# A change to a kernel

A Trainium2 kernel in raw Bass. Each change is traced through the code before it is run; then its result is given, and at the end why.

## The inputs

The reference program's inputs, by name, type and shape:

~~~text
x: float32 [16, 3, 256, 256]
txt: float32 [16, 512, 256]
L0_attn_Wq: float32 [256, 256]
L0_attn_Wk: float32 [256, 256]
L0_attn_Wv: float32 [256, 256]
L0_attn_Wo: float32 [256, 256]
L0_ffn_w_gate: float32 [704, 256]
L0_ffn_w_up: float32 [704, 256]
L0_ffn_w_down: float32 [256, 704]
~~~

## The kernel

This version passes the check below. Parts that the changes do not touch are left out, as marked.

~~~python
from contextlib import ExitStack
import concourse.bass as bass
from concourse import mybir
F32 = mybir.dt.float32
F16 = mybir.dt.float16
BF16 = mybir.dt.bfloat16
U16 = mybir.dt.uint16
U32 = mybir.dt.uint32
ALU = mybir.AluOpType
ACT = mybir.ActivationFunctionType
AX = mybir.AxisListType
P = 128
TILES = 6
PAIRS = TILES // 2
D = 256
KT = D // P
S = TILES * P
IMG_TOKENS = 2 * P
CH = 3
ROWS = 4
PADW = D + 2
INNER = 704
HALF = INNER // 2
KC = 6
CHUNKS = [c * P for c in range(KC - 1)] + [INNER - P]
OVERLAP = KC * P - INNER
BLK = 16
PBLK = 2 * D // BLK
FBLK = INNER // BLK
WROWS = 88
WGRP = INNER // WROWS
EPS = 1e-5
SCALE = 4.0
GRID_MAX = 6.0
SCALE_MIN = 1e-12
TIE_DOWN = 1.0 + 2.0 ** -22
MAGIC = 96.0
EXP_HI = 0x7F80
EXP_BITS = 0x7F800000
TINY = 1e-30
SIZE_DOWN = 2.0 ** -12
PREP = [1, 2, 0]
def early_fusion_kernel(nc, x, txt, Wq, Wk, Wv, Wo, w_gate, w_up, w_down, out):
    B = x.shape[0]
    N = B * PAIRS
    with ExitStack() as ctx:
        def sb(name, shape, dt=F32):
            return ctx.enter_context(nc.sbuf_tensor(name, shape, dt))
        def ps(name, shape):
            return ctx.enter_context(nc.psum_tensor(name, shape, F32))
        def sem(name):
            return ctx.enter_context(nc.semaphore(name))
# ... lines 53 to 95 left out
        qk = sb("qk", [P, 2, KT, D], F16)
        vw = sb("vw", [P, 2, KT, D], F16)
        gT = sb("gT", [P, 2, KT, INNER], F16)
        uT = sb("uT", [P, 2, KT, INNER], F16)
        dT = sb("dT", [P, 2, KC, D], F16)
        w_size = sb("w_size", [P, 5, 2])
        neg_qk = sb("neg_qk", [P, 1])
        wmax = sb("wmax", [P, 2])
        diag = sb("diag", [P, P])
        w_in = sb("w_in", [P, 4, KT, D])
        stage = sb("stage", [P, 4, KT * D])
        wT = stage[:, 0:3].rearrange("p a (k n) -> p a k n", k=KT)
        wprod = stage[:, 3]
        wbuf = w_in[:, :].rearrange("p a k n -> p (a k n)")
        wr = stage[:, :].rearrange("p a n -> p (a n)").bitcast(BF16).rearrange("p (a n) -> p a n", a=2)
# ... lines 111 to 113 left out
        turn = ps("turn", [P, 2, 512])
        rows = ps("rows", [P, 2, 512])
        energy_flat = energy[:, :, :].rearrange("p a b -> p (a b)")[:, 0:S]
        turn_flat = turn[:, :, :].rearrange("p a b -> p (a b)")[:, 0:S]
        attn_w_loaded = sem("attn_w_loaded")
        ffn_w_loaded = sem("ffn_w_loaded")
# ... lines 120 to 122 left out
        consts_ready = sem("consts_ready")
        zeros_ready = sem("zeros_ready")
        w_turned = sem("w_turned")
        w_hi = sem("w_hi")
        w_lo = sem("w_lo")
        w_product = sem("w_product")
        w_copied = sem("w_copied")
        w_diag = sem("w_diag")
        w_spread = sem("w_spread")
        w_scaled = sem("w_scaled")
        w_arg = sem("w_arg")
        w_rounded = sem("w_rounded")
        w_quantised = sem("w_quantised")
# ... lines 136 to 153 left out
        xn_lo = sem("xn_lo")
# ... lines 155 to 166 left out
        prob_lo = sem("prob_lo")
# ... lines 168 to 174 left out
        pair_quantised = sem("pair_quantised")
# ... lines 176 to 187 left out
        hq_rest = sem("hq_rest")
        hq_lo = sem("hq_lo")
# ... lines 190 to 192 left out
        vec_step = sem("vec_step")
        def there(J, off, n=N):
            return not isinstance(J, int) or 0 <= J + off < n
        def has_batch(b):
            return not isinstance(b, int) or 0 <= b < B
        FIRST = -5
        LOOP0 = PAIRS * 2
        TURNS = (N - 4 - LOOP0) // (PAIRS * 2)
        LOOP1 = LOOP0 + TURNS * PAIRS * 2
        END = N + 5
        def run(eng, slot, between=None, around=None):
            for J in range(FIRST, LOOP0):
                slot(J, J // PAIRS, J % PAIRS, J // PAIRS % 2)
                if between and 0 <= J < 3:
                    between(J)
            with eng.Fori(0, TURNS) as turn_no:
                if around:
                    around(turn_no)
                for k in range(2 * PAIRS):
                    slot(turn_no * (2 * PAIRS) + (LOOP0 + k), turn_no * 2 + (LOOP0 + k) // PAIRS,
                         (LOOP0 + k) % PAIRS, (LOOP0 + k) // PAIRS % 2)
            if around:
                around(None)
            for J in range(LOOP1, END):
                slot(J, J // PAIRS, J % PAIRS, J // PAIRS % 2)
        def batch_of(b, j, off):
            return b + (j + off) // PAIRS, (j + off) // PAIRS % 2
        WEIGHTS = ((WROWS, WGRP * D), (WROWS, WGRP * D), (P, KT * INNER))
        TURN_A = 3
        block = ctx.enter_context(nc.Block())
        @block.sync
        def _(sp):
            def load_image(b):
                xr = x[b].rearrange("c (p r) w -> p c r w", r=2)
                sp.dma_start(img[:, :, 1:3, :].rearrange("p c r w -> p c (r w)"),
                             xr.rearrange("p c r w -> p c (r w)")).then_inc(img_loaded, 16)
                sp.dma_start(img[1:P, :, 0, :], xr[0:P - 1, :, 1, :]).then_inc(img_loaded, 16)
                sp.dma_start(img[0:P - 1, :, 3, :], xr[1:P, :, 0, :]).then_inc(img_loaded, 16)
            sp.wait_ge(zeros_ready, 1)
            load_image(0)
            for n, w in enumerate((Wq, Wk, Wv, Wo)):
                sp.dma_start(w_in[:, n], w.rearrange("(k p) n -> p k n", p=P)).then_inc(attn_w_loaded, 16)
            def load_ffn_weight(n):
                w = (w_gate, w_up, w_down)[n]
                parts, cols = WEIGHTS[n]
                if n:
                    sp.wait_ge(w_turned, TURN_A + n * KT)
                sp.dma_start(wbuf[0:parts, 0:cols].rearrange("p (g k) -> p g k", k=w.shape[1]),
                             w.rearrange("(g p) k -> p g k", p=parts)).then_inc(ffn_w_loaded, 16)
            def slot(J, b, j, par):
                if isinstance(J, int) and J == -2:
                    sp.wait_ge(w_product, 2)
                    load_ffn_weight(0)
                part = (j + 1) % PAIRS
                if part < 2 and there(J, 4):
                    bt, dp = batch_of(b, j, 4)
                    if there(J, 1):
                        sp.wait_ge(ln1_var, J + 1 + 1)
                    if there(J, -1):
                        sp.wait_ge(attn_taken, 2 * (J - 1) + 2)
                    sp.dma_start(h[:, (par + dp) % 2, 2 + 2 * part:4 + 2 * part, :],
                                 txt[bt].rearrange("(p r) d -> p r d", p=P)[:, 2 * part:2 * part + 2, :])\
                        .then_inc(text_loaded[part], 16)
                if j == 0 and has_batch(b + 2):
                    sp.wait_ge(vdiff_ready, b + 2)
                    sp.wait_ge(vsum_ready, b + 2)
                    sp.wait_ge(smooth_ready, b + 2)
                    load_image(b + 2)
                if there(J, -4):
                    bo, _ = batch_of(b, j, -4)
                    q = (j - 4) % PAIRS
                    sp.wait_ge(down_taken, 2 * (J - 4) + 2)
                    dst = out[bo][0:IMG_TOKENS].rearrange("(p r) d -> p r d", p=P) if q == 0 else \
                        out[bo][IMG_TOKENS:S].rearrange("(p r) d -> p r d", p=P)[:, 2 * q - 2:2 * q, :]
                    sp.dma_start(dst, res[:, q]).then_inc(out_stored[q], 16)
            run(sp, slot, lambda J: load_ffn_weight(J + 1) if J < 2 else None)
            for q in range(PAIRS):
                sp.wait_ge(out_stored[q], 16 * B)
        @block.gpsimd
        def _(pool):
            nc.gpsimd.memset(ident[:], 0.0).then_inc(pool_step, 1)
            pool.wait_ge(pool_step, 1)
            nc.gpsimd.affine_select(out=ident[:], in_=ident[:], compare_op=ALU.not_equal, fill=1.0, base=0,
                                    pattern=[[-1, P]], channel_multiplier=1).then_inc(pool_step, 1)
            nc.gpsimd.memset(half_pow[:], -0.5)
            nc.gpsimd.memset(ones[:], 1.0)
            pool.wait_ge(pool_step, 2)
            nc.gpsimd.tensor_scalar(neg_ident[:], ident[:], -1.0, 0.0, ALU.mult, ALU.add).then_inc(consts_ready, 1)
            def times_blocks(o, a, s):
                n = s.shape[-1]
                return nc.gpsimd.tensor_tensor(o.rearrange("p (n k) -> p n k", k=BLK),
                                               a.rearrange("p (n k) -> p n k", k=BLK),
                                               s.unsqueeze(2).broadcast_to([o.shape[0], n, BLK]), ALU.mult)
            def ffn_weight(n):
                parts, cols = WEIGHTS[n]
                w, s = wbuf[0:parts, 0:cols], wscale[0:parts, :, 0:cols // BLK]
                pool.wait_ge(w_scaled, n + 1)
                times_blocks(w, w, s[:, 3]).then_inc(w_arg, 1)
                pool.wait_ge(w_rounded, n + 1)
                times_blocks(w, wr[0:parts, 0, 0:cols], s[:, 1]).then_inc(w_quantised, 1)
            def ffn_arg_of(f, t):
                pool.wait_ge(ffn_scaled, 2 * f + t + 1)
                times_blocks(ffn_v[:, t], gated[:, t], ffn_s[:, t, 3]).then_inc(ffn_arg, 1)
            def ffn_value_of(f, t):
                pool.wait_ge(ffn_rounded, 2 * f + t + 1)
                times_blocks(ffn_v[:, t], ffn_r[:, 2], ffn_s[:, t, 4]).then_inc(ffn_quantised, 1)
            def slot(J, b, j, par):
                if there(J, -4):
                    ffn_arg_of(J - 4, 1)
                if j == 1 and has_batch(b + 1):
                    pool.wait_ge(rooted, b + 1 + 1)
                    nc.gpsimd.tensor_tensor(grad[:, 0, 0], grad[:, 0, 0], grad[:, 0, 1], ALU.add)\
                        .then_inc(channel_sum, 1)
                    pool.wait_ge(channel_sum, 2 * (b + 1) + 1)
                    nc.gpsimd.tensor_tensor(grad[:, 0, 0], grad[:, 0, 0], grad[:, 0, 2], ALU.add)\
                        .then_inc(channel_sum, 1)
                if there(J, -4):
                    ffn_value_of(J - 4, 1)
                if there(J, -1):
                    pool.wait_ge(ln2_var, J - 1 + 1)
                    nc.gpsimd.tensor_tensor(rstd2[:], var2[:, 3], half_pow[:], ALU.pow).then_inc(ln2_rstd, 1)
                if there(J, 4):
                    pool.wait_ge(ln1_var, J + 4 + 1)
                    nc.gpsimd.tensor_tensor(rstd[:], var[:, 3], half_pow[:], ALU.pow).then_inc(ln1_rstd, 1)
                if there(J, -1):
                    pool.wait_ge(pair_scaled, J - 1 + 1)
                    times_blocks(pair_v[:], pair_x[:], pair_s[:, 3]).then_inc(pair_arg, 1)
                if j == 1 and has_batch(b + 2):
                    bs = b + 2
                    pool.wait_ge(img_loaded, 48 * bs + 48)
                    if not isinstance(bs, int) or bs > 0:
                        pool.wait_ge(grad_y, bs)
                    else:
                        pool.wait_ge(zeros_ready, 3)
                    nc.gpsimd.tensor_tensor(vsum[:], img[:, :, 0:2, :], img[:, :, 2:4, :], ALU.add)\
                        .then_inc(vsum_ready, 1)
                if j == 2 and has_batch(b + 2):
                    pool.wait_ge(vdiff_ready, b + 2 + 1)
                    nc.gpsimd.tensor_tensor(hsum[:], vdiff[:, :, :, 0:D], vdiff[:, :, :, 2:PADW], ALU.add)\
                        .then_inc(hsum_ready, 1)
                if there(J, -1):
                    pool.wait_ge(pair_rounded, J - 1 + 1)
                    times_blocks(pair_v[:], pair_r[:, 2], pair_s[:, 1]).then_inc(pair_quantised, 1)
                if j == 0 and has_batch(b + 1):
                    pool.wait_ge(squared, 2 * (b + 1) + 2)
                    nc.gpsimd.tensor_tensor(grad[:, 0], grad[:, 0], grad[:, 1], ALU.add).then_inc(square_sum, 1)
                if there(J, -3):
                    ffn_arg_of(J - 3, 0)
                    ffn_value_of(J - 3, 0)
                if j == 1 and has_batch(b + 2):
                    nc.gpsimd.tensor_tensor(vdiff[:, :, :, 1:D + 1], img[:, :, 2:4, :], img[:, :, 0:2, :],
                                            ALU.subtract).then_inc(vdiff_ready, 1)
                if j == 2 and has_batch(b + 2):
                    bs = b + 2
                    pool.wait_ge(smooth_ready, bs + 1)
                    if not isinstance(bs, int) or bs > 0:
                        pool.wait_ge(image_tokens, bs)
                    nc.gpsimd.tensor_tensor(grad[:, 0], smooth[:, :, :, 2:PADW], smooth[:, :, :, 0:D],
                                            ALU.subtract).then_inc(grad_x, 1)
            run(pool, slot, ffn_weight)
        @block.scalar
        def _(act):
            for n in range(TURN_A):
                act.wait_ge(w_turned, n + 1)
                nc.scalar.copy(wT[:, n].rearrange("p k n -> p (k n)"), turn[:, 0, :]).then_inc(w_hi, 1)
            for n in range(2):
                act.wait_ge(w_product, n + 1)
                if n:
                    act.wait_ge(w_lo, 1)
                nc.scalar.copy(wprod, rows[:, n, :]).then_inc(w_copied, 1)
            def ffn_weight(n):
                for k in range(KT):
                    act.wait_ge(w_turned, TURN_A + n * KT + k + 1)
                    if n < 2:
                        nc.scalar.copy((gT, uT)[n][:, 0, k].rearrange("p (a b) -> p a b", a=2),
                                       turn[:, :, 0:HALF]).then_inc(w_hi, 1)
                    else:
                        nc.scalar.copy(dT[:, 0, :, k * P:(k + 1) * P],
                                       turn_flat.rearrange("p (c n) -> p c n", c=KC)).then_inc(w_hi, 1)
            def turned_copy(dst, src, ready, n, done):
                act.wait_ge(ready, n)
                nc.scalar.copy(dst, src).then_inc(done, 1)
            def slot(J, b, j, par):
                def exp(t):
                    act.wait_ge(max_ready, 2 * J + t + 1)
                    nc.scalar.activation(prob[:, t, :], prob[:, t, :], ACT.Exp, bias=negmax[:, t:t + 1], scale=-1.0,
                                         accum_out=rowsum[:, t:t + 1]).then_inc(exp_ready, 1)
                def silu(t, a):
                    f = J - 3
                    act.wait_ge(gate_up_ready, 4 * f + 2 * t + a + 1)
                    if a == 0 and (not isinstance(f, int) or f > 0):
                        act.wait_ge(ffn_arg, 2 * (f - 1) + t + 1)
                    nc.scalar.activation(gated[:, t, a * HALF:(a + 1) * HALF], gu[:, 0, 0:HALF], ACT.Silu,
                                         scale=w_size[:, 2, 0:1]).then_inc(silu_ready, 1)
                def square(g):
                    act.wait_ge(grad_scale, b + 1 + 1)
                    nc.scalar.activation(grad[:, g], grad[:, g], ACT.Square, scale=grad_size[:, 3:4])\
                        .then_inc(squared, 1)
# ... lines 391 to 403 left out
                if j == 0 and has_batch(b + 1):
                    for g, made in enumerate((grad_x, grad_y)):
                        act.wait_ge(made, b + 1 + 1)
                        if g:
                            act.wait_ge(grad_abs, 2 * (b + 1) + 1)
                        nc.scalar.activation(smooth[:, :, :, 1:D + 1], grad[:, g], ACT.Abs, scale=SIZE_DOWN,
                                             accum_out=grad_size[:, g:g + 1]).then_inc(grad_abs, 1)
# ... lines 411 to 413 left out
                    turned_copy(hq[0], turn_flat, hq_turned, 2 * (J - 4) + 2, hq_hi)
                if there(J, -3):
                    silu(0, 0)
                if j == 0 and has_batch(b + 1):
                    square(0)
                if there(J, -4):
                    turned_copy(hq[1], turn_flat, hq_rest, 2 * (J - 4) + 2, hq_lo)
                if there(J, 3):
                    turned_copy(yT[:, dp, 0, :, tok], rows[:, 1, :].rearrange("p (k t) -> p k t", k=KT),
                                y_ready, J + 3 + 1, y_hi)
# ... lines 424 to 442 left out
                if j == 0 and has_batch(b + 1):
                    act.wait_ge(square_sum, b + 1 + 1)
                    nc.scalar.activation(grad[:, 0], grad[:, 0], ACT.Sqrt).then_inc(rooted, 1)
            run(act, slot, ffn_weight)
        @block.tensor
        def _(pe):
            def mm(o, l, r, first, last):
                return nc.tensor.matmul(o, l, r, start=first, stop=last)
            def mm3(o, l, r, first, last):
                mm(o, l[0], r[0], first, False)
                mm(o, l[0], r[1], False, False)
                return mm(o, l[1], r[0], False, last)
            def flip(src, dst, first):
                return nc.tensor.matmul(dst, src, ident[0:src.shape[0], 0:src.shape[0]], start=first, stop=True,
                                        is_transpose=True, skip_group_check=True)
            def flip_row(src, starts):
                for c, s in enumerate(starts):
                    last = flip(src[:, s:s + P], turn_flat[:, c * P:(c + 1) * P], c % 4 == 0)
                return last
            def take_hi(hi):
                for lo_, hi_ in ((0, 512), (512, S)):
                    last = nc.tensor.matmul(turn_flat[:, lo_:hi_], neg_ident[:], hi[:, lo_:hi_], start=False,
                                            stop=True, skip_group_check=True)
                return last
            pe.wait_ge(consts_ready, 1)
            pe.wait_ge(attn_w_loaded, 64)
            for n in range(TURN_A):
                if n:
                    pe.wait_ge(w_hi, n)
                for m in range(KT):
                    for k in range(KT):
                        last = flip(w_in[:, n, k, m * P:(m + 1) * P],
                                    turn[:, 0, (m * KT + k) * P:(m * KT + k + 1) * P], m + k == 0)
                last.then_inc(w_turned, 1)
            pe.wait_ge(w_hi, TURN_A)
            for n, (lhs, rhs) in enumerate(((wT[:, 0], wT[:, 1]), (wT[:, 2], w_in[:, 3]))):
                for k in range(KT):
                    for m in range(KT):
                        last = mm(rows[:, n, k * D:(k + 1) * D], lhs[:, m, k * P:(k + 1) * P], rhs[:, m, :],
                                  m == 0, m == KT - 1)
                last.then_inc(w_product, 1)
            def spread(n, parts):
                pe.wait_ge(w_diag, n + 1)
                mm(turn[:, 0, 0:parts], ones[0:parts, :], diag[0:parts, 0:parts], True, True).then_inc(w_spread, 1)
            spread(0, P)
            spread(1, P)
            pe.wait_ge(w_lo, 2)
            def ffn_weight(n):
                parts, cols = WEIGHTS[n]
                pe.wait_ge(prob_lo, 2 * n + 2)
                spread(2 + n, parts)
                pe.wait_ge(w_quantised, n + 1)
                for k in range(KT):
                    if k:
                        pe.wait_ge(w_lo, 2 + n * KT + k)
                    if n < 2:
                        for g in range(WGRP):
                            last = flip(wbuf[0:parts, g * D + k * P:g * D + (k + 1) * P],
                                        turn[:, g // 4, (g % 4) * WROWS:(g % 4 + 1) * WROWS], g % 4 == 0)
                    else:
                        last = flip_row(wbuf[:, k * INNER:(k + 1) * INNER], CHUNKS)
                    last.then_inc(w_turned, 1)
                pe.wait_ge(w_lo, 2 + (n + 1) * KT)
                if n == 2:
                    pe.wait_ge(zeros_ready, 5)
            def slot(J, b, j, par):
                def energies(t):
                    tile = 2 * j + t
                    if t:
                        pe.wait_ge(max_ready, 2 * J + 1)
                    else:
                        pe.wait_ge(y_lo, J - j + PAIRS)
                        if not isinstance(J, int) or J > 0:
                            pe.wait_ge(max_ready, 2 * J)
                    for bank, (lo_, hi_) in enumerate(((0, 512), (512, S))):
                        for k in range(KT):
                            last = mm3(energy[:, bank, 0:hi_ - lo_],
                                       [yT[:, par, q, k, tile * P:(tile + 1) * P] for q in range(2)],
                                       [xnT[:, par, q, k, lo_:hi_] for q in range(2)], k == 0, k == KT - 1)
                    last.then_inc(energy_ready, 1)
                def turn_prob(t):
                    pe.wait_ge(exp_ready, 2 * J + t + 1)
                    if t:
                        pe.wait_ge(prob_lo, 2 * J + 1)
                    elif there(J, -4):
                        pe.wait_ge(hq_lo, 2 * (J - 4) + 2)
                    flip_row(prob[:, t], range(0, S, P)).then_inc(prob_turned, 1)
                def rest_prob(t):
                    pe.wait_ge(prob_hi, 2 * J + t + 1)
                    take_hi(probT[:, t, 0]).then_inc(prob_rest, 1)
# ... lines 533 to 550 left out
                def turn_hq(f, t):
                    pe.wait_ge(ffn_quantised, 2 * f + t + 1)
                    flip_row(ffn_v[:, t], CHUNKS).then_inc(hq_turned, 1)
                def rest_hq(f, t):
                    pe.wait_ge(hq_hi, 2 * f + t + 1)
                    take_hi(hqT[:, 0].rearrange("p k t -> p (k t)")).then_inc(hq_rest, 1)
                def down(f, t, bank):
                    pe.wait_ge(hq_lo, 2 * f + t + 1)
                    for c in range(KC):
                        last = mm3(rows[:, bank, 0:D], [hqT[:, q, c, :] for q in range(2)],
# ... lines 561 to 573 left out
                if there(J, -2) or there(J, 3):
                    if there(J, -4):
                        pe.wait_ge(hq_lo, 2 * (J - 4) + 1)
                    elif there(J, -1):
                        pe.wait_ge(prob_lo, 2 * (J - 1) + 2)
                if there(J, -2):
                    pe.wait_ge(pair_quantised, J - 2 + 1)
                    for a in range(2):
                        for k in range(KT):
# ... lines 583 to 585 left out
                if there(J, 3):
                    pe.wait_ge(xn_ready, J + 3 + 1)
                    if there(J, 2):
                        pe.wait_ge(xn_lo, J + 3)
                    for k in range(KT):
                        for a in range(2):
# ... lines 592 to 669 left out
                if there(J, -3):
                    gate_up(1, 1)
                    if there(J, 0):
                        pe.wait_ge(prob_lo, 2 * J + 2)
                    elif there(J, -4):
                        pe.wait_ge(hq_lo, 2 * (J - 4) + 2)
                    turn_hq(J - 3, 0)
            run(pe, slot, ffn_weight)
        @block.vector
        def _(dve):
            step = [0, 0, 0]
            def tick(ins):
                ins.then_inc(vec_step, 1)
                step[1] += 1
                return step_now()
            def step_now():
                return step[0] + step[1]
            def settle(mark=None):
                dve.wait_ge(vec_step, step_now() if mark is None else mark)
            def block_max(src, s):
                return tick(nc.vector.tensor_reduce(s, src.rearrange("p (n k) -> p n k", k=BLK), AX.X, ALU.max,
                                                    apply_absolute_value=True))
            def block_scales(s, mark):
                settle(mark)
                down = tick(nc.vector.tensor_scalar(s[:, 2], s[:, 0], TIE_DOWN / GRID_MAX, SCALE_MIN, ALU.mult,
                                                    ALU.max))
                tick(nc.vector.tensor_scalar(s[:, 1], s[:, 0], 1.0 / GRID_MAX, SCALE_MIN, ALU.mult, ALU.max))
                return down
            def upper_half(v, r):
                upper = v.bitcast(U16).rearrange("p (n two) -> p n two", two=2)[:, :, 1]
                return tick(nc.vector.tensor_scalar(r[:, 0].bitcast(U16), upper, 1, None, ALU.bitwise_or))
            def exponent(r, mark):
                settle(mark)
                return tick(nc.vector.tensor_scalar(r[:, 1].bitcast(U16), r[:, 0].bitcast(U16), EXP_HI, None,
                                                    ALU.bitwise_and))
            def rounding_constant(r, mark):
                settle(mark)
                return tick(nc.vector.tensor_scalar(r[:, 1], r[:, 1], 1.0, MAGIC, ALU.max, ALU.mult))
            def add_constant(r, mark):
                settle(mark)
                return tick(nc.vector.tensor_tensor(r[:, 0], r[:, 0], r[:, 1], ALU.add))
            def grid_value(r, mark, into=2):
                settle(mark)
                return nc.vector.tensor_tensor(r[:, into], r[:, 0], r[:, 1], ALU.subtract)
            def lo_part(dst, src, hi, ready, n, done):
                dve.wait_ge(ready, n)
                nc.vector.tensor_tensor(dst, src, hi, ALU.subtract).then_inc(done, 1)
            def size_of(n, parts):
                nc.vector.tensor_scalar(diag[0:parts, 0:parts], ident[0:parts, 0:parts], wmax[0:parts, 0:1], None,
                                        ALU.mult).then_inc(w_diag, 1)
                dve.wait_ge(w_spread, n + 1)
                tick(nc.vector.tensor_reduce(wmax[:, 1:2], turn[:, 0, 0:parts], AX.X, ALU.max))
                settle()
                tick(nc.vector.tensor_scalar(w_size[:, n, 0:1].bitcast(U32), wmax[:, 1:2].bitcast(U32), EXP_BITS,
                                             None, ALU.bitwise_and))
                settle()
                tick(nc.vector.tensor_scalar(w_size[:, n, 0:1], w_size[:, n, 0:1], TINY, None, ALU.max))
                settle()
                tick(nc.vector.reciprocal(w_size[:, n, 1:2], w_size[:, n, 0:1]))
            nc.vector.memset(img[:], 0.0).then_inc(zeros_ready, 1)
            nc.vector.memset(smooth[:], 0.0).then_inc(zeros_ready, 1)
            nc.vector.memset(vdiff[:], 0.0).then_inc(zeros_ready, 1)
            dve.wait_ge(zeros_ready, 3)
            dve.wait_ge(consts_ready, 1)
            for n, w in enumerate((qk, vw)):
                dve.wait_ge(w_copied, n + 1)
                tick(nc.vector.tensor_reduce(wmax[:, 0:1], wprod, AX.X, ALU.max, apply_absolute_value=True))
                settle()
                size_of(n, P)
                settle()
                hi = w[:, 0].rearrange("p k n -> p (k n)")
                tick(nc.vector.tensor_scalar(hi, wprod, w_size[:, n, 1:2], None, ALU.mult))
                settle()
                nc.vector.scalar_tensor_tensor(w[:, 1].rearrange("p k n -> p (k n)"), wprod, w_size[:, n, 1:2],
                                               hi, ALU.mult, ALU.subtract).then_inc(w_lo, 1)
            tick(nc.vector.tensor_scalar(neg_qk[:], w_size[:, 0, 0:1], -SCALE, None, ALU.mult))
            def ffn_weight(n):
                parts, cols = WEIGHTS[n]
                w, s, r = wbuf[0:parts, 0:cols], wscale[0:parts, :, 0:cols // BLK], wr[0:parts, :, 0:cols]
                dve.wait_ge(ffn_w_loaded, 16 * (n + 1))
                mark = block_max(w, s[:, 0])
                settle(mark)
                tick(nc.vector.tensor_reduce(wmax[0:parts, 0:1], s[:, 0], AX.X, ALU.max))
                settle()
                size_of(2 + n, parts)
                block_scales(s, mark)
                settle()
                tick(nc.vector.tensor_scalar(s[:, 1], s[:, 1], w_size[0:parts, 2 + n, 1:2], None, ALU.mult))
                nc.vector.reciprocal(s[:, 3], s[:, 2]).then_inc(w_scaled, 1)
                dve.wait_ge(w_arg, n + 1)
                mark = exponent(r, upper_half(w, r))
                mark = add_constant(r, rounding_constant(r, mark))
                grid_value(r, mark, 0).then_inc(w_rounded, 1)
                for k in range(KT):
                    at = TURN_A + n * KT + k + 1
                    if n < 2:
                        w2 = (gT, uT)[n]
                        lo_part(w2[:, 1, k].rearrange("p (a b) -> p a b", a=2), turn[:, :, 0:HALF],
                                w2[:, 0, k].rearrange("p (a b) -> p a b", a=2), w_hi, at, w_lo)
                    else:
                        lo_part(dT[:, 1, :, k * P:(k + 1) * P], turn_flat.rearrange("p (c n) -> p c n", c=KC),
                                dT[:, 0, :, k * P:(k + 1) * P], w_hi, at, w_lo)
                if n == 2:
                    dve.wait_ge(w_lo, 2 + 3 * KT)
                    for part in range(2):
                        nc.vector.memset(dT[0:OVERLAP, part, KC - 1, :], 0.0).then_inc(zeros_ready, 1)
            def half_moments(st, v, mark):
                settle(mark)
                return (tick(nc.vector.tensor_tensor(v[:, 1], st[:, :, 1], st[:, :, 4], ALU.subtract)),
                        tick(nc.vector.tensor_tensor(v[:, 0], st[:, :, 1], st[:, :, 4], ALU.add)),
                        tick(nc.vector.tensor_tensor(v[:, 2], st[:, :, 2], st[:, :, 5], ALU.add)))
# ... lines 781 to 786 left out
            def sum_squares(v, mark):
                settle(mark)
                return tick(nc.vector.scalar_tensor_tensor(v[:, 2], v[:, 1], D / 4.0, v[:, 2], ALU.mult, ALU.add))
            def var_eps(v, mark, done):
                settle(mark)
                nc.vector.tensor_scalar(v[:, 3], v[:, 2], 1.0 / D, EPS, ALU.mult, ALU.add).then_inc(done, 1)
            def slot(J, b, j, par):
                att, prev, ffn, old = there(J, 0), there(J, -1), there(J, -3), there(J, -4)
# ... lines 795 to 806 left out
                def gate(f, t, a):
                    dve.wait_ge(silu_ready, 4 * f + 2 * t + a + 1)
                    g = gated[:, t, a * HALF:(a + 1) * HALF]
                    nc.vector.scalar_tensor_tensor(g, gu[:, 1, 0:HALF], w_size[:, 3, 0:1], g, ALU.mult, ALU.mult)\
                        .then_inc(gated_ready, 1)
                def hidden_max(f, t):
                    dve.wait_ge(gated_ready, 4 * f + 2 * t + 2)
                    return block_max(gated[:, t], ffn_s[:, t, 0])
# ... lines 815 to 827 left out
                def finish(f, t, bank):
                    q = (j - 4) % PAIRS
                    bf, fp = batch_of(b, j, -4)
                    dve.wait_ge(down_ready, 2 * f + t + 1)
                    if t == 0 and there(J, -7):
                        dve.wait_ge(out_stored[q], 16 * bf)
                    nc.vector.scalar_tensor_tensor(res[:, q, t, :], rows[:, bank, 0:D], down_s[:, t:t + 1],
                                                   h1[:, (par + fp) % 2, 2 * q + t, :], ALU.mult, ALU.add)\
                        .then_inc(down_taken, 1)
# ... lines 837 to 959 left out
                if prev:
                    grid_value(pair_r, mark).then_inc(pair_rounded, 1)
                if later:
                    normalise(1)
# ... lines 964 to 973 left out
                    finish(J - 4, 1, 1)
                if ffn:
                    mark = rounding_constant(ffn_r, mark)
                    mark = add_constant(ffn_r, mark)
                    grid_value(ffn_r, mark).then_inc(ffn_rounded, 1)
                    gate(J - 3, 1, 0)
                if j == 1 and has_batch(b + 2):
                    dve.wait_ge(vsum_ready, b + 2 + 1)
                    nc.vector.scalar_tensor_tensor(smooth[:, :, :, 1:D + 1], img[:, :, 1:3, :], 2.0, vsum[:],
                                                   ALU.mult, ALU.add).then_inc(smooth_ready, 1)
                if j == 2 and has_batch(b + 2):
                    bs = b + 2
# ... lines 986 to 988 left out
                    nc.vector.scalar_tensor_tensor(grad[:, 1], vdiff[:, :, :, 1:D + 1], 2.0, hsum[:],
                                                   ALU.mult, ALU.add).then_inc(grad_y, 1)
                if att:
                    residual(J, 0, 0)
            STEPS_TURN = 304
            def around(turn_no):
                if turn_no is None:
                    print("steps in a turn", step[1])
                    assert step[1] == STEPS_TURN or STEPS_TURN == 0
                    step[0] = step[2] + TURNS * STEPS_TURN
                else:
                    step[2] = step[0] + step[1]
                    step[0] = step[2] + turn_no * STEPS_TURN
                step[1] = 0
            run(dve, slot, ffn_weight, around)
_INS = ['x', 'txt', 'L0_attn_Wq', 'L0_attn_Wk', 'L0_attn_Wv', 'L0_attn_Wo', 'L0_ffn_w_gate', 'L0_ffn_w_up',
        'L0_ffn_w_down']
_OUTS = [((16, 768, 256), 'float32')]
def kernel(**inputs):
# ... lines 1008 to 1013 left out
    for name in _INS:
        a = _np.ascontiguousarray(inputs[name])
        arrays[f"in_{name}_dram"] = a
        args.append(nc.dram_tensor(f"in_{name}_dram", a.shape, _mybir.dt.from_np(a.dtype), kind="ExternalInput").ap())
    for i, (shape, dtype) in enumerate(_OUTS):
        dt = _mybir.dt.from_np(_np.dtype(dtype))
        args.append(nc.dram_tensor(f"out_{i}_dram", shape, dt, kind="ExternalOutput").ap())
# ... lines 1021 to 1024 left out
~~~

## The check

Each version is built for the chip and then run in the instruction-level simulator with its race detector on. The run must end, and the outputs must be finite and agree with the reference within bounds. A version can fail by a data race, a semaphore race, a deadlock, NaN or inf, wrong values, a read of memory that it has not written, or a refusal by the build. The simulator fills memory that was never written with NaN and refuses most reads of bytes that still belong to an earlier tile. The race detector takes semaphore waits and drains, with what follows from them, as order. Queue order serves between TensorE's matmuls and transposes, except in the row-tile case below; on another engine it does not order a compute instruction's write after an earlier compute instruction's read, whatever the distance. It also counts as data races, when nothing orders them, two engines on one PSUM bank and 32-partition quadrant, reads included; two matmuls from different row tiles of one tiling mode into one bank and quadrant; and two Pool instructions in which different Q7 cores both read or both write the same 16 partitions, the cores being counted from each operand's start partition. A wait on an engine's compute instruction covers its earlier compute instructions. Most reads of SBUF or PSUM bytes last written under another tensor's name are refused, padding included.

## Change 1, to the kernel above

~~~diff
--- before.py
+++ after.py
@@ -200,11 +200,14 @@
         TURNS = (N - 4 - LOOP0) // (PAIRS * 2)
         LOOP1 = LOOP0 + TURNS * PAIRS * 2
         END = N + 5
-        def run(eng, slot, between=None, around=None):
+        WEIGHT_STEPS = {-4: [("attention", 0)], -3: [("scale", 0), ("round", 0)], -2: [("turn", 0)],
+                        -1: [("scale", 1), ("round", 1)], 0: [("turn", 1)], 1: [("scale", 2), ("round", 2)],
+                        2: [("turn", 2)]}
+        def run(eng, slot, weight, around=None):
             for J in range(FIRST, LOOP0):
                 slot(J, J // PAIRS, J % PAIRS, J // PAIRS % 2)
-                if between and 0 <= J < 3:
-                    between(J)
+                for what, n in WEIGHT_STEPS.get(J, ()):
+                    weight(what, n)
             with eng.Fori(0, TURNS) as turn_no:
                 if around:
                     around(turn_no)
@@ -240,9 +243,6 @@
                 sp.dma_start(wbuf[0:parts, 0:cols].rearrange("p (g k) -> p g k", k=w.shape[1]),
                              w.rearrange("(g p) k -> p g k", p=parts)).then_inc(ffn_w_loaded, 16)
             def slot(J, b, j, par):
-                if isinstance(J, int) and J == -2:
-                    sp.wait_ge(w_product, 2)
-                    load_ffn_weight(0)
                 part = (j + 1) % PAIRS
                 if part < 2 and there(J, 4):
                     bt, dp = batch_of(b, j, 4)
@@ -265,7 +265,13 @@
                     dst = out[bo][0:IMG_TOKENS].rearrange("(p r) d -> p r d", p=P) if q == 0 else \
                         out[bo][IMG_TOKENS:S].rearrange("(p r) d -> p r d", p=P)[:, 2 * q - 2:2 * q, :]
                     sp.dma_start(dst, res[:, q]).then_inc(out_stored[q], 16)
-            run(sp, slot, lambda J: load_ffn_weight(J + 1) if J < 2 else None)
+            def weight(what, n):
+                if what == "attention":
+                    sp.wait_ge(w_product, 2)
+                    load_ffn_weight(0)
+                elif what == "turn" and n < 2:
+                    load_ffn_weight(n + 1)
+            run(sp, slot, weight)
             for q in range(PAIRS):
                 sp.wait_ge(out_stored[q], 16 * B)
         @block.gpsimd
@@ -283,13 +289,15 @@
                 return nc.gpsimd.tensor_tensor(o.rearrange("p (n k) -> p n k", k=BLK),
                                                a.rearrange("p (n k) -> p n k", k=BLK),
                                                s.unsqueeze(2).broadcast_to([o.shape[0], n, BLK]), ALU.mult)
-            def ffn_weight(n):
+            def weight(what, n):
                 parts, cols = WEIGHTS[n]
                 w, s = wbuf[0:parts, 0:cols], wscale[0:parts, :, 0:cols // BLK]
-                pool.wait_ge(w_scaled, n + 1)
-                times_blocks(w, w, s[:, 3]).then_inc(w_arg, 1)
-                pool.wait_ge(w_rounded, n + 1)
-                times_blocks(w, wr[0:parts, 0, 0:cols], s[:, 1]).then_inc(w_quantised, 1)
+                if what == "scale":
+                    pool.wait_ge(w_scaled, n + 1)
+                    times_blocks(w, w, s[:, 3]).then_inc(w_arg, 1)
+                if what == "round":
+                    pool.wait_ge(w_rounded, n + 1)
+                    times_blocks(w, wr[0:parts, 0, 0:cols], s[:, 1]).then_inc(w_quantised, 1)
             def ffn_arg_of(f, t):
                 pool.wait_ge(ffn_scaled, 2 * f + t + 1)
                 times_blocks(ffn_v[:, t], gated[:, t], ffn_s[:, t, 3]).then_inc(ffn_arg, 1)
@@ -349,26 +357,28 @@
                         pool.wait_ge(image_tokens, bs)
                     nc.gpsimd.tensor_tensor(grad[:, 0], smooth[:, :, :, 2:PADW], smooth[:, :, :, 0:D],
                                             ALU.subtract).then_inc(grad_x, 1)
-            run(pool, slot, ffn_weight)
+            run(pool, slot, weight)
         @block.scalar
         def _(act):
-            for n in range(TURN_A):
-                act.wait_ge(w_turned, n + 1)
-                nc.scalar.copy(wT[:, n].rearrange("p k n -> p (k n)"), turn[:, 0, :]).then_inc(w_hi, 1)
-            for n in range(2):
-                act.wait_ge(w_product, n + 1)
-                if n:
-                    act.wait_ge(w_lo, 1)
-                nc.scalar.copy(wprod, rows[:, n, :]).then_inc(w_copied, 1)
-            def ffn_weight(n):
-                for k in range(KT):
-                    act.wait_ge(w_turned, TURN_A + n * KT + k + 1)
-                    if n < 2:
-                        nc.scalar.copy((gT, uT)[n][:, 0, k].rearrange("p (a b) -> p a b", a=2),
-                                       turn[:, :, 0:HALF]).then_inc(w_hi, 1)
-                    else:
-                        nc.scalar.copy(dT[:, 0, :, k * P:(k + 1) * P],
-                                       turn_flat.rearrange("p (c n) -> p c n", c=KC)).then_inc(w_hi, 1)
+            def weight(what, n):
+                if what == "attention":
+                    for n in range(TURN_A):
+                        act.wait_ge(w_turned, n + 1)
+                        nc.scalar.copy(wT[:, n].rearrange("p k n -> p (k n)"), turn[:, 0, :]).then_inc(w_hi, 1)
+                    for n in range(2):
+                        act.wait_ge(w_product, n + 1)
+                        if n:
+                            act.wait_ge(w_lo, 1)
+                        nc.scalar.copy(wprod, rows[:, n, :]).then_inc(w_copied, 1)
+                if what == "turn":
+                    for k in range(KT):
+                        act.wait_ge(w_turned, TURN_A + n * KT + k + 1)
+                        if n < 2:
+                            nc.scalar.copy((gT, uT)[n][:, 0, k].rearrange("p (a b) -> p a b", a=2),
+                                           turn[:, :, 0:HALF]).then_inc(w_hi, 1)
+                        else:
+                            nc.scalar.copy(dT[:, 0, :, k * P:(k + 1) * P],
+                                           turn_flat.rearrange("p (c n) -> p c n", c=KC)).then_inc(w_hi, 1)
             def turned_copy(dst, src, ready, n, done):
                 act.wait_ge(ready, n)
                 nc.scalar.copy(dst, src).then_inc(done, 1)
@@ -414,10 +424,10 @@
                     turned_copy(hq[0], turn_flat, hq_turned, 2 * (J - 4) + 2, hq_hi)
                 if there(J, -3):
                     silu(0, 0)
+                if there(J, -4):
+                    turned_copy(hq[1], turn_flat, hq_rest, 2 * (J - 4) + 2, hq_lo)
                 if j == 0 and has_batch(b + 1):
                     square(0)
-                if there(J, -4):
-                    turned_copy(hq[1], turn_flat, hq_rest, 2 * (J - 4) + 2, hq_lo)
                 if there(J, 3):
                     turned_copy(yT[:, dp, 0, :, tok], rows[:, 1, :].rearrange("p (k t) -> p k t", k=KT),
                                 y_ready, J + 3 + 1, y_hi)
@@ -443,7 +453,7 @@
                 if j == 0 and has_batch(b + 1):
                     act.wait_ge(square_sum, b + 1 + 1)
                     nc.scalar.activation(grad[:, 0], grad[:, 0], ACT.Sqrt).then_inc(rooted, 1)
-            run(act, slot, ffn_weight)
+            run(act, slot, weight)
         @block.tensor
         def _(pe):
             def mm(o, l, r, first, last):
@@ -464,47 +474,57 @@
                     last = nc.tensor.matmul(turn_flat[:, lo_:hi_], neg_ident[:], hi[:, lo_:hi_], start=False,
                                             stop=True, skip_group_check=True)
                 return last
-            pe.wait_ge(consts_ready, 1)
-            pe.wait_ge(attn_w_loaded, 64)
-            for n in range(TURN_A):
-                if n:
-                    pe.wait_ge(w_hi, n)
-                for m in range(KT):
-                    for k in range(KT):
-                        last = flip(w_in[:, n, k, m * P:(m + 1) * P],
-                                    turn[:, 0, (m * KT + k) * P:(m * KT + k + 1) * P], m + k == 0)
-                last.then_inc(w_turned, 1)
-            pe.wait_ge(w_hi, TURN_A)
-            for n, (lhs, rhs) in enumerate(((wT[:, 0], wT[:, 1]), (wT[:, 2], w_in[:, 3]))):
-                for k in range(KT):
-                    for m in range(KT):
-                        last = mm(rows[:, n, k * D:(k + 1) * D], lhs[:, m, k * P:(k + 1) * P], rhs[:, m, :],
-                                  m == 0, m == KT - 1)
-                last.then_inc(w_product, 1)
             def spread(n, parts):
                 pe.wait_ge(w_diag, n + 1)
                 mm(turn[:, 0, 0:parts], ones[0:parts, :], diag[0:parts, 0:parts], True, True).then_inc(w_spread, 1)
-            spread(0, P)
-            spread(1, P)
-            pe.wait_ge(w_lo, 2)
-            def ffn_weight(n):
+            def turn_free(J):
+                if J >= 0:
+                    pe.wait_ge(prob_lo, 2 * J + 2)
+                else:
+                    pe.wait_ge(xn_lo, J + 3 + 1)
+            def weight(what, n):
+                if what == "attention":
+                    pe.wait_ge(consts_ready, 1)
+                    pe.wait_ge(attn_w_loaded, 64)
+                    for n in range(TURN_A):
+                        if n:
+                            pe.wait_ge(w_hi, n)
+                        for m in range(KT):
+                            for k in range(KT):
+                                last = flip(w_in[:, n, k, m * P:(m + 1) * P],
+                                            turn[:, 0, (m * KT + k) * P:(m * KT + k + 1) * P], m + k == 0)
+                        last.then_inc(w_turned, 1)
+                    pe.wait_ge(w_hi, TURN_A)
+                    for n, (lhs, rhs) in enumerate(((wT[:, 0], wT[:, 1]), (wT[:, 2], w_in[:, 3]))):
+                        for k in range(KT):
+                            for m in range(KT):
+                                last = mm(rows[:, n, k * D:(k + 1) * D], lhs[:, m, k * P:(k + 1) * P],
+                                          rhs[:, m, :], m == 0, m == KT - 1)
+                        last.then_inc(w_product, 1)
+                    spread(0, P)
+                    spread(1, P)
+                    pe.wait_ge(w_lo, 2)
                 parts, cols = WEIGHTS[n]
-                pe.wait_ge(prob_lo, 2 * n + 2)
-                spread(2 + n, parts)
-                pe.wait_ge(w_quantised, n + 1)
-                for k in range(KT):
-                    if k:
-                        pe.wait_ge(w_lo, 2 + n * KT + k)
-                    if n < 2:
-                        for g in range(WGRP):
-                            last = flip(wbuf[0:parts, g * D + k * P:g * D + (k + 1) * P],
-                                        turn[:, g // 4, (g % 4) * WROWS:(g % 4 + 1) * WROWS], g % 4 == 0)
-                    else:
-                        last = flip_row(wbuf[:, k * INNER:(k + 1) * INNER], CHUNKS)
-                    last.then_inc(w_turned, 1)
-                pe.wait_ge(w_lo, 2 + (n + 1) * KT)
-                if n == 2:
-                    pe.wait_ge(zeros_ready, 5)
+                at = [J for J in WEIGHT_STEPS if (what, n) in WEIGHT_STEPS[J]]
+                if what == "scale":
+                    turn_free(at[0])
+                    spread(2 + n, parts)
+                if what == "turn":
+                    turn_free(at[0])
+                    pe.wait_ge(w_quantised, n + 1)
+                    for k in range(KT):
+                        if k:
+                            pe.wait_ge(w_lo, 2 + n * KT + k)
+                        if n < 2:
+                            for g in range(WGRP):
+                                last = flip(wbuf[0:parts, g * D + k * P:g * D + (k + 1) * P],
+                                            turn[:, g // 4, (g % 4) * WROWS:(g % 4 + 1) * WROWS], g % 4 == 0)
+                        else:
+                            last = flip_row(wbuf[:, k * INNER:(k + 1) * INNER], CHUNKS)
+                        last.then_inc(w_turned, 1)
+                    pe.wait_ge(w_lo, 2 + (n + 1) * KT)
+                    if n == 2:
+                        pe.wait_ge(zeros_ready, 5)
             def slot(J, b, j, par):
                 def energies(t):
                     tile = 2 * j + t
@@ -576,6 +596,9 @@
                         pe.wait_ge(hq_lo, 2 * (J - 4) + 1)
                     elif there(J, -1):
                         pe.wait_ge(prob_lo, 2 * (J - 1) + 2)
+                for what, n in WEIGHT_STEPS.get(J - 1, ()) if isinstance(J, int) else ():
+                    if what == "scale":
+                        pe.wait_ge(w_scaled, n + 1)
                 if there(J, -2):
                     pe.wait_ge(pair_quantised, J - 2 + 1)
                     for a in range(2):
@@ -674,7 +697,7 @@
                     elif there(J, -4):
                         pe.wait_ge(hq_lo, 2 * (J - 4) + 2)
                     turn_hq(J - 3, 0)
-            run(pe, slot, ffn_weight)
+            run(pe, slot, weight)
         @block.vector
         def _(dve):
             step = [0, 0, 0]
@@ -731,48 +754,53 @@
             nc.vector.memset(vdiff[:], 0.0).then_inc(zeros_ready, 1)
             dve.wait_ge(zeros_ready, 3)
             dve.wait_ge(consts_ready, 1)
-            for n, w in enumerate((qk, vw)):
-                dve.wait_ge(w_copied, n + 1)
-                tick(nc.vector.tensor_reduce(wmax[:, 0:1], wprod, AX.X, ALU.max, apply_absolute_value=True))
-                settle()
-                size_of(n, P)
-                settle()
-                hi = w[:, 0].rearrange("p k n -> p (k n)")
-                tick(nc.vector.tensor_scalar(hi, wprod, w_size[:, n, 1:2], None, ALU.mult))
-                settle()
-                nc.vector.scalar_tensor_tensor(w[:, 1].rearrange("p k n -> p (k n)"), wprod, w_size[:, n, 1:2],
-                                               hi, ALU.mult, ALU.subtract).then_inc(w_lo, 1)
-            tick(nc.vector.tensor_scalar(neg_qk[:], w_size[:, 0, 0:1], -SCALE, None, ALU.mult))
-            def ffn_weight(n):
+            def weight(what, n):
+                if what == "attention":
+                    for n, w in enumerate((qk, vw)):
+                        dve.wait_ge(w_copied, n + 1)
+                        tick(nc.vector.tensor_reduce(wmax[:, 0:1], wprod, AX.X, ALU.max, apply_absolute_value=True))
+                        settle()
+                        size_of(n, P)
+                        settle()
+                        hi = w[:, 0].rearrange("p k n -> p (k n)")
+                        tick(nc.vector.tensor_scalar(hi, wprod, w_size[:, n, 1:2], None, ALU.mult))
+                        settle()
+                        nc.vector.scalar_tensor_tensor(w[:, 1].rearrange("p k n -> p (k n)"), wprod,
+                                                       w_size[:, n, 1:2], hi, ALU.mult, ALU.subtract)\
+                            .then_inc(w_lo, 1)
+                    tick(nc.vector.tensor_scalar(neg_qk[:], w_size[:, 0, 0:1], -SCALE, None, ALU.mult))
                 parts, cols = WEIGHTS[n]
                 w, s, r = wbuf[0:parts, 0:cols], wscale[0:parts, :, 0:cols // BLK], wr[0:parts, :, 0:cols]
-                dve.wait_ge(ffn_w_loaded, 16 * (n + 1))
-                mark = block_max(w, s[:, 0])
-                settle(mark)
-                tick(nc.vector.tensor_reduce(wmax[0:parts, 0:1], s[:, 0], AX.X, ALU.max))
-                settle()
-                size_of(2 + n, parts)
-                block_scales(s, mark)
-                settle()
-                tick(nc.vector.tensor_scalar(s[:, 1], s[:, 1], w_size[0:parts, 2 + n, 1:2], None, ALU.mult))
-                nc.vector.reciprocal(s[:, 3], s[:, 2]).then_inc(w_scaled, 1)
-                dve.wait_ge(w_arg, n + 1)
-                mark = exponent(r, upper_half(w, r))
-                mark = add_constant(r, rounding_constant(r, mark))
-                grid_value(r, mark, 0).then_inc(w_rounded, 1)
-                for k in range(KT):
-                    at = TURN_A + n * KT + k + 1
-                    if n < 2:
-                        w2 = (gT, uT)[n]
-                        lo_part(w2[:, 1, k].rearrange("p (a b) -> p a b", a=2), turn[:, :, 0:HALF],
-                                w2[:, 0, k].rearrange("p (a b) -> p a b", a=2), w_hi, at, w_lo)
-                    else:
-                        lo_part(dT[:, 1, :, k * P:(k + 1) * P], turn_flat.rearrange("p (c n) -> p c n", c=KC),
-                                dT[:, 0, :, k * P:(k + 1) * P], w_hi, at, w_lo)
-                if n == 2:
-                    dve.wait_ge(w_lo, 2 + 3 * KT)
-                    for part in range(2):
-                        nc.vector.memset(dT[0:OVERLAP, part, KC - 1, :], 0.0).then_inc(zeros_ready, 1)
+                if what == "scale":
+                    dve.wait_ge(ffn_w_loaded, 16 * (n + 1))
+                    mark = block_max(w, s[:, 0])
+                    settle(mark)
+                    tick(nc.vector.tensor_reduce(wmax[0:parts, 0:1], s[:, 0], AX.X, ALU.max))
+                    settle()
+                    size_of(2 + n, parts)
+                    block_scales(s, mark)
+                    settle()
+                    tick(nc.vector.tensor_scalar(s[:, 1], s[:, 1], w_size[0:parts, 2 + n, 1:2], None, ALU.mult))
+                    nc.vector.reciprocal(s[:, 3], s[:, 2]).then_inc(w_scaled, 1)
+                if what == "round":
+                    dve.wait_ge(w_arg, n + 1)
+                    mark = exponent(r, upper_half(w, r))
+                    mark = add_constant(r, rounding_constant(r, mark))
+                    grid_value(r, mark, 0).then_inc(w_rounded, 1)
+                if what == "turn":
+                    for k in range(KT):
+                        at = TURN_A + n * KT + k + 1
+                        if n < 2:
+                            w2 = (gT, uT)[n]
+                            lo_part(w2[:, 1, k].rearrange("p (a b) -> p a b", a=2), turn[:, :, 0:HALF],
+                                    w2[:, 0, k].rearrange("p (a b) -> p a b", a=2), w_hi, at, w_lo)
+                        else:
+                            lo_part(dT[:, 1, :, k * P:(k + 1) * P], turn_flat.rearrange("p (c n) -> p c n", c=KC),
+                                    dT[:, 0, :, k * P:(k + 1) * P], w_hi, at, w_lo)
+                    if n == 2:
+                        dve.wait_ge(w_lo, 2 + 3 * KT)
+                        for part in range(2):
+                            nc.vector.memset(dT[0:OVERLAP, part, KC - 1, :], 0.0).then_inc(zeros_ready, 1)
             def half_moments(st, v, mark):
                 settle(mark)
                 return (tick(nc.vector.tensor_tensor(v[:, 1], st[:, :, 1], st[:, :, 4], ALU.subtract)),
@@ -974,9 +1002,9 @@
                     finish(J - 4, 1, 1)
                 if ffn:
                     mark = rounding_constant(ffn_r, mark)
+                    gate(J - 3, 1, 0)
                     mark = add_constant(ffn_r, mark)
                     grid_value(ffn_r, mark).then_inc(ffn_rounded, 1)
-                    gate(J - 3, 1, 0)
                 if j == 1 and has_batch(b + 2):
                     dve.wait_ge(vsum_ready, b + 2 + 1)
                     nc.vector.scalar_tensor_tensor(smooth[:, :, :, 1:D + 1], img[:, :, 1:3, :], 2.0, vsum[:],
@@ -1000,7 +1028,7 @@
                     step[2] = step[0] + step[1]
                     step[0] = step[2] + turn_no * STEPS_TURN
                 step[1] = 0
-            run(dve, slot, ffn_weight, around)
+            run(dve, slot, weight, around)
 _INS = ['x', 'txt', 'L0_attn_Wq', 'L0_attn_Wk', 'L0_attn_Wv', 'L0_attn_Wo', 'L0_ffn_w_gate', 'L0_ffn_w_up',
         'L0_ffn_w_down']
 _OUTS = [((16, 768, 256), 'float32')]
~~~

### Trace

1. Hunks in order.
   - `WEIGHT_STEPS` replaces `between`: attention after slot -4; scale and round 0/1/2 after slots -3/-1/1; turn 0/1/2 after slots -2/0/2.
   - SP: FFN loads (`wbuf`, `ffn_w_loaded`) move into `weight`.
   - Pool: the two multiplies are split into scale and round.
   - ACT: `wT`, `wprod`, `gT`/`uT`/`dT` copies move; the `hq[1]` copy now precedes `square(0)`.
   - PE: attention products move after slot -4; `turn_free` is new; slot J waits on `w_scaled` if scale ran after slot J-1.
   - DVE: the weight code is split; `gate(J-3, 1, 0)` moves above `add_constant`.

2. Python names. In `weight("attention", 0)` the inner `for n` loops rebind `n`, leaving 1 on PE, ACT and DVE. On PE, `WEIGHTS[1]` is valid and `at` becomes an empty list, but `at[0]` is read only under "scale" and "turn", where `n` is untouched. On DVE the slices `w, s, r` for n=1 are built and unused. Pool issues nothing for attention. In the Fori body J is not an int, so `isinstance(J, int)` skips the new loop.

3. Do slots -5 and -4 need the products? `there(J, 3)` first holds at J=-3, and ACT's printed `yT` copy sits under it. Attention runs on PE after slot -4 and ends with `pe.wait_ge(w_lo, 2)`, so `qk` and `vw` are complete. DVE waited `w_copied` 2 before the second `w_lo`, so ACT's reads of `rows` are finished before y reuses bank 1. The `consts_ready` wait moved too; every printed use of `ident` on PE comes later. The left-out PE lines cannot be checked for an earlier use.

4. Start-up cycle? SP slot -4 loads text, then waits `w_product` 2. That needs PE and ACT past slot -4 and `attn_w_loaded` 64, which SP issued at the start. SP slot -3 (j=0, b=-1) then needs `vdiff_ready`, `vsum_ready` and `smooth_ready` at 1. Those come from slot -5 of Pool and DVE (j=1, b=-2), before attention. No loop appears.

5. First FFN trip. `load_ffn_weight(0)` overwrites `w_in` after `w_product` 2; PE's last reads of it finished there. DVE scale 0 waits `ffn_w_loaded` 16, reduces, writes `diag` and increments `w_diag` to 3. PE does `turn_free(-3)`: `xn_lo` >= 1, then `spread(2, 88)` into `turn[:, 0]`, `w_spread` 3. DVE reads `turn`, finishes the scales and sets `w_scaled` 1. Pool multiplies (`w_arg` 1), DVE rounds (`w_rounded` 1), Pool multiplies (`w_quantised` 1).

6. Is `xn_lo` >= J+4 the right count? Slot J waits `xn_lo` J+3 for the previous pair's turn, so the pair of slot J gives J+4. For -3, -2 and -1 this is 1, 2 and 3, matching `J + 3 + 1`. The wait covers DVE's read of `turn`, and through DVE's wait on the ACT high copy also ACT's read. For J=0, 1, 2 it is `prob_lo` 2, 4, 6, the last use of `turn` in slots that have no hq yet (`turn_hq` begins at J=3).

7. After scale, DVE still reads `turn[:, 0]` in its `tensor_reduce`. What stops the next slot's transposes from entering that bank? The new loop: at J=-2 it waits `w_scaled` 1, at J=0 it waits 2, at J=2 it waits 3. `w_scaled` is on a later DVE instruction, and a wait covers the earlier ones. It stands before the first printed `turn` write of the slot, the pair transpose at J=2 included. Old `turn_hq` writes cannot precede it, since f < 0 there. The bank conflict is excluded.

8. Does this wait deadlock? PE slot -2 waits for DVE scale 0, which follows DVE slot -3 and `w_spread` 3, which PE issued before slot -2. The same shape holds at slots 0 and 2. Pool waits on `w_scaled` only after its slot -3, whose work DVE slot -3 can use. Nothing printed makes DVE slot J wait on Pool or PE slot J+1.

9. Turn 0 after slot -2: PE waits `xn_lo` 2 and `w_quantised` 1, flips, sets `w_turned` 4; ACT copies; DVE subtracts after `w_hi` 4, giving `w_lo` 3. PE's k=1 waits `w_lo` 3, and finally `w_lo` 4. ACT's counts `TURN_A + n * KT + k + 1` match. Slot -1 may then use `turn`. Last trip: turn 2 ends with `w_lo` 8 and `zeros_ready` 5, and the memsets follow DVE's own `w_lo` 8 wait.

10. Reuse of `wbuf`, `wscale` and `wr`. SP after turn 0 waits `w_turned` 5, so PE's reads of weight 0 are done, and through `w_quantised` Pool's are too. DVE scale 1 after slot -1 waits `ffn_w_loaded` 32, so its write of `s[:, 0]` and `upper_half`'s write of `wr` come after Pool's reads. Weight 2 needs `w_turned` 7 after slot 0, then 48. SP's slot -1 text load follows a `w_turned` 5 wait that PE meets before its slot -1.

11. `wr` overlays `wT` and `wprod` in `stage`. DVE's last read of `wprod` is the second `w_lo` instruction; queue order alone would not order `upper_half` after it. The chain `w_scaled` 1, Pool, `w_arg` 1 runs through a later DVE instruction and back, so it is ordered. PE's reads of `wT` ended with `w_product`, waited by ACT before `w_copied`.

12. `vec_step` marks: `step_now()` counts in emission order, and moving blocks keeps the emitted sequence and the count consistent. `gate` does not tick, so the 304 of the loop turn is unchanged. `neg_qk` is written after slot -4, with `settle()` calls in scale 0 behind it before any J=0 use.

13. `w_size` readers: silu uses index 2 and gate index 3 from J=3. They were written by scale 0 (after -3) and scale 1 (after -1), and PE waited `w_scaled` before producing `gate_up_ready`. Scale 2 ends before slot 2's transposes, ahead of every `down`.

14. Can the moved gate hang? It waits `silu_ready` 4f+3 before `ffn_rounded` 2f+1. That silu needs `gate_up` for t=1 and `ffn_arg` 2(f-1)+2, which Pool issues at the head of the slot. `ffn_rounded` feeds `ffn_value_of(J-3, 0)`, then `turn_hq(J-3, 0)`, which PE issues after `gate_up(1, 1)` at the slot's end. ACT's `hq[0]` copy of it comes late in the same slot. No printed line makes silu(1, 0) depend on that rounding; the place of silu(1, 0) in ACT's slot is left out. The gate touches `gated[:, 1]`, while Pool's `ffn_arg_of(J-3, 0)` reads `gated[:, 0]`.

15. `hq[1]` before `square(0)`: the copy waits `hq_rest`, whose chain is ACT's own `hq_hi` copy just above it. `square(0)` waits `grad_scale`, and nothing printed makes `hq_rest` depend on `squared`. The two touch different buffers, `hq[1]` and `grad`.

16. Weighing: no fault was found in the printed lines. The riskiest new access is the spread into `turn[:, 0]` left unread by DVE when PE enters the next slot, closed by `pe.wait_ge(w_scaled, n + 1)`. The remaining doubt is a cycle through left-out lines around the moved gate. The forecast is a pass.

Verdict before the run: it passes the check (chance of passing: 83 in 100).

### Result

The version passed the check.

## Why change 1 passed

A near version failed with a data race:

~~~text
PsumBankConflict: PSUM bank conflict (core 0): PE WRITE(turn) and the earlier DVE READ(turn) both use PSUM bank 4, partitions 0-31, and nothing orders them: the earlier instruction is DVE instruction #185 and engine PE is only synchronized with DVE instructions through #184.
Prior Instruction I-6752 : DVE TensorReduce wait:S[w_spread]>=5 out=[dt.float32@wmax_set+1:[[2, 128], [1, 1]]] in=[dt.float32@turn_set:[[1024, 128], [1, 128]]] op=AluOpType.max axis=AxisListType.X  update:S[vec_step]++1
[cut]
~~~

From that version to this one:

~~~diff
--- before.py
+++ after.py
@@ -597,4 +597,7 @@
                     elif there(J, -1):
                         pe.wait_ge(prob_lo, 2 * (J - 1) + 2)
+                for what, n in WEIGHT_STEPS.get(J - 1, ()) if isinstance(J, int) else ():
+                    if what == "scale":
+                        pe.wait_ge(w_scaled, n + 1)
                 if there(J, -2):
                     pe.wait_ge(pair_quantised, J - 2 + 1)
~~~

The risky place is PE entering a slot right after a scale step, while DVE may still be reading `turn[:, 0, 0:parts]` in `size_of`. The passing version has `pe.wait_ge(w_scaled, n + 1)` ahead of the slot's first printed `turn` write. `w_scaled` is raised by the `reciprocal` that follows the reduce on DVE, and by the check's rule a wait on an engine's compute instruction covers its earlier compute instructions.

The near version lacks only those three lines. Its message names PE `WRITE(turn)` against a DVE `TensorReduce` waiting `S[w_spread]>=5`. Spreads 0 and 1 give 1 and 2, and scale n gives n + 3, so 5 is scale 2, run after slot 1; the reduce's 128 columns agree. PE is ordered only through DVE #184, and the reduce is #185. The PE write is likely the pair transpose of slot 2, the first slot where `there(J, -2)` holds: its `pair_quantised` wait reaches only DVE work from before scale 2. The message cuts off before naming it.

The earlier kernel was protected by PE waiting `w_quantised` and `w_lo` inside the same `ffn_weight` call, before any later slot.

The rule is the check's, shown by the message; the PSUM page of the Trainium skill likewise makes simultaneous access to one bank and quadrant an error.

On a chip. No chip run of this version is shown, and a pass in the simulator leaves that open.

The trace in hindsight. The forecast was right, and step 7 decided it: it asked what keeps the next slot's transposes out of the bank DVE is reading and closed it with the `w_scaled` loop, the pair transpose of slot 2 included. The near run confirms that place. Step 11 names the wrong writer over `wprod`: `upper_half` writes `r[:, 0]`, which lies over `stage[:, 0:2]`, part of `wT`, while `exponent` writes `r[:, 1]`, which lies over `wprod`; `exponent` also follows the `w_arg` wait, so the order it claims holds.

Recounted: `w_turned` 5 and 7, `xn_lo` 1 to 3, `prob_lo` 2, 4, 6, `w_lo` 8, and `silu_ready` 4f+3 all agree with the code.

The pass settles, for the simulator, the doubt in step 16 about a cycle around the moved gate. Step 14 rested on left-out lines for where `silu(1, 0)` stands, and for placing ACT's copy of that hq; step 3 left possible unprinted uses of `ident` open.

To carry over. When setup work is split across pipeline slots, check for each PSUM read left on another engine that PE waits on that reader, or a later compute instruction or drain of that engine, directly or through another engine that waited for it, before its next write to the bank. The old waits may have moved with a later stage.
